# A change to a kernel

A Trainium2 kernel in raw Bass. Each change is traced through the code before it is run; then its result is given, and at the end why.

## The inputs

From the reference program:

~~~python
kernel_name = 'mk_decoder_preln_d2_seqx_r8_2c9508'
~~~

The reference program's inputs, by name, type and shape:

~~~text
x: float32 [32, 128, 128]
ctx_1024: float32 [32, 128, 128]
L0_attn_qkv_w: float32 [384, 128]
L0_attn_qkv_b: float32 [384]
L0_attn_out_w: float32 [128, 128]
L0_attn_out_b: float32 [128]
L0_attn_decay_alpha: float32 [16]
L0_xattn_Wq1: float32 [16, 128, 8]
L0_xattn_bq1: float32 [16, 8]
L0_xattn_Wk1: float32 [16, 128, 8]
L0_xattn_bk1: float32 [16, 8]
L0_xattn_Wv1: float32 [16, 128, 8]
L0_xattn_bv1: float32 [16, 8]
L0_xattn_Wo1: float32 [128, 128]
L0_xattn_bo1: float32 [128]
L0_xattn_Wq2: float32 [16, 128, 8]
L0_xattn_bq2: float32 [16, 8]
L0_xattn_Wk2: float32 [16, 128, 8]
L0_xattn_bk2: float32 [16, 8]
L0_xattn_Wv2: float32 [16, 128, 8]
L0_xattn_bv2: float32 [16, 8]
L0_xattn_Wo2: float32 [128, 128]
L0_xattn_bo2: float32 [128]
L0_ffn_gate_w: float32 [8, 128]
L0_ffn_gate_b: float32 [8]
L0_ffn_w1: float32 [8, 128, 512]
L0_ffn_b1: float32 [8, 512]
L0_ffn_w2: float32 [8, 512, 128]
L0_ffn_b2: float32 [8, 128]
L1_attn_Wq: float32 [8, 8]
L1_attn_Wk: float32 [8, 8]
L1_attn_Wv: float32 [8, 8]
L1_attn_W_out: float32 [128, 128]
L1_attn_b_out: float32 [128]
L1_ffn_Wg: float32 [128, 8]
L1_ffn_bg: float32 [8]
L1_ffn_W1: float32 [8, 128, 512]
L1_ffn_b1: float32 [8, 512]
L1_ffn_W2: float32 [8, 512, 128]
L1_ffn_b2: float32 [8, 128]
~~~

## The kernel

This version passes the check below. Parts that the changes do not touch are left out, as marked.

~~~python
from contextlib import ExitStack, contextmanager
import numpy as np
import concourse.bass as bass
from concourse import mybir
ALU = mybir.AluOpType
ACT = mybir.ActivationFunctionType
AX = mybir.AxisListType
F32 = mybir.dt.float32
BF16 = mybir.dt.bfloat16
U32 = mybir.dt.uint32
P = 128
NSEQ = 32
H = 16
HD = 8
GS = 2
NG = NSEQ // GS
GT = GS * P
RING = 4
HB = 4
NB = H // HB
EPS = 1e-5
DECAY = 0.9
NE = 8
FF = 512
FC = FF // P
CAP = 640
TB = 8
BT = NSEQ * P // TB
Q_PART = (0, 0, 0, 1, 1, 2)
K_PART = (0, 1, 2, 0, 1, 0)
PAIRS = len(Q_PART)
ROWS_QK = PAIRS * HD
ROWS_ALL = ROWS_QK + 2
def wait(eng, sem, count, most=None, unit=1):
    if isinstance(count, int):
        if most is not None:
            count = min(count, most)
        if count <= 0:
            return
    eng.wait_ge(sem, count * unit)
def settle(eng, passed):
    eng.sem_inc(passed, 1)
@contextmanager
def semaphores(nc):
    taken = []
    def take(name):
        taken.append(nc.alloc_semaphore(name))
        return taken[-1]
    yield take
    nc.clear_and_free_semaphores(taken)
    nc.all_engine_barrier()
def attention_stage(nc, name, X, w, scale, extra, q_from_h, kv_dram, h_out, hT, const, x_dram=None):
    with semaphores(nc) as take, ExitStack() as ctx:
        def sb(n, shape, dt=F32):
            return ctx.enter_context(nc.sbuf_tensor(f"{name}_{n}", shape, dt))
        def psum(n, shape):
            return ctx.enter_context(nc.psum_tensor(f"{name}_{n}", shape, F32))
        def sem(n):
            return take(f"{name}_{n}")
        own_kv = kv_dram is None
        ps_s = psum("ps_s", [P, 2, 512])
        ps_t = psum("ps_t", [P, 2, 512])
        ps_o = psum("ps_o", [P, NB, P])
        ps_x = psum("ps_x", [P, 512])
        ps_q = psum("ps_q", [P, 512])
        ps_e = psum("ps_e", [P, 512])
        wq, wk, wv, wo = (sb(k, [P, P]) for k in ("wq", "wk", "wv", "wo"))
        bq, bk = sb("bq", [P, 1]), sb("bk", [P, 1])
        bqs = sb("bqs", [P, 1])
# ... lines 70 to 74 left out
        vareps = sb("vareps", [P, GS])
        rstd = sb("rstd", [P, GS])
        xnT = sb("xnT", [P, GT])
        qf, kf = sb("qf", [P, GT]), sb("kf", [P, GT])
        rest = sb("rest", [P, GT])
        qp, kp = sb("qp", [P, 3, GT], BF16), sb("kp", [P, 3, GT], BF16)
        qst = sb("qst", [ROWS_ALL, RING, H, GT], BF16)
        kst = sb("kst", [ROWS_ALL, RING, H, GT], BF16)
        v1 = sb("v1", [P, RING, GS, H, 32])
        mx = sb("mx", [P, 2, H])
        mp = sb("mp", [H, 2, 2, P], BF16)
        pt = sb("pt", [P, NB, HB * P])
        osb = sb("osb", [P, GS, NB * P])
        rden = sb("rden", [P, H])
        on = sb("on", [P, GS, P])
        oT = sb("oT", [P, GT])
        passed_pool, passed_dve, passed_sync = sem("passed_pool"), sem("passed_dve"), sem("passed_sync")
        w_in = sem("w_in")
        bias_ready = sem("bias_ready")
        set_up = sem("set_up")
        in_dma = [sem(f"in_dma{k}") for k in range(6 if x_dram is not None else 2)]
        stats_a, stats_ready, var_ready, rstd_ready = sem("stats_a"), sem("stats_ready"), sem("var_ready"), sem("rstd_ready")
        xn_ready, xtr_done, xT_ready = sem("xn_ready"), sem("xtr_done"), sem("xT_ready")
        q_done, k_done, v_done = sem("q_done"), sem("k_done"), sem("v_done")
        qf_ready, kf_ready, v_ready = sem("qf_ready"), sem("kf_ready"), sem("v_ready")
        part, q_split, k_split = sem("part"), sem("q_split"), sem("k_split")
        stack_dma = [sem(f"stack_dma{k}") for k in range(RING)]
        s_ready, s_max = sem("s_ready"), sem("s_max")
        mtr_done, m_hi, m_split = sem("mtr_done"), sem("m_hi"), sem("m_split")
        m_dma = [sem(f"m_dma{k}") for k in range(2)]
        t_ready, p_ready, pv_done = sem("t_ready"), sem("p_ready"), sem("pv_done")
        o_copied, otr_done, den_ready, o_normed = sem("o_copied"), sem("otr_done"), sem("den_ready"), sem("o_normed")
        ontr_done, oT_ready, oproj_done, biased, x_done = sem("ontr_done"), sem("oT_ready"), sem("oproj_done"), sem("biased"), sem("x_done")
        N_W = 4 + (2 if w["bq"] is not None else 0) + (1 if w["bv"] is not None else 0) + 1
        def schedule(eng, body, engines_loop):
            for i in range(-4, 1):
                body(eng, i, i % RING, i // RING)
            with engines_loop(0, 3) as lap:
                for t in range(1, 1 + RING):
                    body(eng, lap * RING + t, t % RING, lap + t // RING)
            for i in range(1 + 3 * RING, NG + 1):
                body(eng, i, i % RING, i // RING)
        def wrap(g):
            return g if isinstance(g, int) else g % NG
        def seq_on(n):
            return not isinstance(n, int) or 0 <= n < NSEQ
        def group_on(g):
            return not isinstance(g, int) or 0 <= g < NG
        block = ctx.enter_context(nc.Block())
        @block.sync
        def _(sync):
            for tile, key in ((wq, "wq"), (wk, "wk"), (wv, "wv"), (wo, "wo")):
                sync.dma_start(tile[:, :], w[key]).then_inc(w_in, 16)
            if w["bq"] is not None:
                sync.dma_start(bq[:, :], w["bq"]).then_inc(w_in, 16)
                sync.dma_start(bk[:, :], w["bk"]).then_inc(w_in, 16)
            if w["bv"] is not None:
                sync.dma_start(bv[:, :], w["bv"].partition_broadcast(P)).then_inc(w_in, 16)
            if h_out:
                sync.dma_start(bo_col[:, :], w["bo"].rearrange("(a b) -> a b", b=1)).then_inc(w_in, 16)
            else:
                sync.dma_start(bo[:, :], w["bo"].partition_broadcast(P)).then_inc(w_in, 16)
            if x_dram is not None:
                for g in range(NG):
                    sync.dma_start(X[:, GS * g:GS * (g + 1), :],
                                   x_dram[GS * g:GS * (g + 1)].rearrange("s t d -> t s d")).then_inc(in_dma[min(g, 5)], 16)
            sync.wait_ge(set_up, 2)
            def body(sync, i, r, lap):
                p1, p2 = i + 4, i + 3
                if not own_kv and group_on(p1):
                    wait(sync, xtr_done, p1 - 1)
                    settle(sync, passed_sync)
                    sync.dma_start(xn[:, r % 2, :, :], kv_dram[bass.ds(wrap(p1) * GS, GS)].rearrange("s t d -> t s d")).then_inc(in_dma[r % 2], 16)
                if seq_on(2 * i + 2):
                    max_rows(sync, 2 * i + 2, 0, (r + 1) % RING)
                if group_on(p2):
                    slot = (r + 3) % RING
                    wait(sync, t_ready, (p2 - RING + 1) * GS * NB)
                    settle(sync, passed_sync)
                    wait(sync, q_split, p2 + 1)
                    for k in range(PAIRS):
                        sync.dma_start(qst[HD * k:HD * (k + 1), slot, :, :], qp[:, Q_PART[k], :]).then_inc(stack_dma[slot], 16)
                if seq_on(2 * i + 3):
                    max_rows(sync, 2 * i + 3, 1, (r + 1) % RING)
                if group_on(p2):
                    wait(sync, k_split, p2 + 1)
                    for k in range(PAIRS):
                        sync.dma_start(kst[HD * k:HD * (k + 1), slot, :, :], kp[:, K_PART[k], :]).then_inc(stack_dma[slot], 16)
            def max_rows(sync, m, s, slot):
                wait(sync, m_split, m + 1)
                settle(sync, passed_sync)
                for k in range(2):
                    sync.dma_start(qst[ROWS_QK + k:ROWS_QK + k + 1, slot, :, s * P:(s + 1) * P],
                                   mp[:, s, k, :]).then_inc(m_dma[s], 16)
            schedule(sync, body, sync.Fori)
        @block.gpsimd
        def _(pool):
            nc.gpsimd.memset(v1[:, :, :, :, :], 0.0).then_inc(part, 1)
            pool.wait_ge(part, 1)
            nc.gpsimd.memset(v1[:, :, :, :, HD:HD + 1], 1.0).then_inc(set_up, 1)
            pool.wait_ge(set_up, 1)
            nc.gpsimd.memset(kst[32:ROWS_ALL, :, :, :], 1.0).then_inc(set_up, 1)
            def split(pool, src, dst, ready, done, g, n0):
                wait(pool, ready, g + 1)
                settle(pool, passed_pool)
                nc.gpsimd.tensor_copy(dst[:, 0, :], src[:, :]).then_inc(part, 1)
                wait(pool, part, n0 + 1)
                nc.gpsimd.tensor_tensor(rest[:, :], src[:, :], dst[:, 0, :], ALU.subtract).then_inc(part, 1)
                wait(pool, part, n0 + 2)
                settle(pool, passed_pool)
                nc.gpsimd.tensor_copy(dst[:, 1, :], rest[:, :]).then_inc(part, 1)
                wait(pool, part, n0 + 3)
                nc.gpsimd.tensor_tensor(dst[:, 2, :], rest[:, :], dst[:, 1, :], ALU.subtract).then_inc(done, 1)
            def body(pool, i, r, lap):
                p1, p2 = i + 4, i + 3
                if group_on(p2):
                    prev = (r + 2) % RING
                    wait(pool, stack_dma[prev], lap + (r + 2) // RING + 1, unit=16 * 2 * PAIRS)
                    wait(pool, k_split, p2)
                    split(pool, qf, qp, qf_ready, q_split, p2, 1 + 6 * p2)
                    wait(pool, q_split, p2 + 1)
                    split(pool, kf, kp, kf_ready, k_split, p2, 1 + 6 * p2 + 3)
                if own_kv and group_on(p1):
                    wait(pool, stats_ready, p1 + 1)
                    settle(pool, passed_pool)
                    nc.gpsimd.tensor_scalar(vareps[:, :], stat[:, :, 1], EPS, None, ALU.add).then_inc(var_ready, 1)
                    wait(pool, var_ready, p1 + 1)
                    nc.gpsimd.tensor_tensor(rstd[:, :], vareps[:, :], const["minus_half"][:, 0:GS], ALU.pow).then_inc(rstd_ready, 1)
            schedule(pool, body, pool.Fori)
        @block.vector
        def _(dve):
            dve.wait_ge(w_in, 16 * N_W)
            if w["bq"] is not None:
                dve.tensor_scalar(bqs[:, :], bq[:, :], scale, None, ALU.mult).then_inc(bias_ready, 1)
            dve.wait_ge(set_up, 2)
            def smax(dve, m, s, c):
                wait(dve, s_ready, m * NB + c + 1)
                if c == 0:
                    wait(dve, mtr_done, m - 1)
                dve.tensor_reduce(mx[:, s, HB * c:HB * (c + 1)], ps_s[:, c % 2, :].rearrange("q (h k) -> q h k", h=HB),
                                  AX.X, ALU.max).then_inc(s_max, 1)
            def msplit(dve, m, s, uses):
                wait(dve, mtr_done, m + 1)
                wait(dve, m_dma[s], uses, unit=32)
                dve.tensor_scalar(mp[:, s, 0, :], ps_q[0:H, 0:P], -1.0, None, ALU.mult).then_inc(m_hi, 1)
                wait(dve, m_hi, m + 1)
                dve.scalar_tensor_tensor(out=mp[:, s, 1, :], in0=ps_q[0:H, 0:P], scalar=-1.0, in1=mp[:, s, 0, :],
                                         op0=ALU.mult, op1=ALU.subtract).then_inc(m_split, 1)
            def normalise(dve, n, s):
                wait(dve, otr_done, n + 1)
                heads = ps_e[:, :].rearrange("q (h e) -> q h e", e=32)
                dve.reciprocal(rden[:, :], heads[:, :, HD:HD + 1].rearrange("q h e -> q (h e)")).then_inc(den_ready, 1)
                wait(dve, den_ready, n + 1)
                dve.tensor_tensor(on[:, s, :].rearrange("q (h e) -> q h e", e=HD), heads[:, :, 0:HD],
                                  rden[:, :].unsqueeze(2).to_broadcast([P, H, HD]), ALU.mult).then_inc(o_normed, 1)
            def body(dve, i, r, lap):
                p1, p2 = i + 4, i + 3
                for s in range(GS):
                    m = 2 * i + 3 + s
                    for c in range(NB):
                        if seq_on(m):
                            smax(dve, m, (1 + s) % 2, c)
                        at = (s, c)
                        if at == (0, 0) and seq_on(2 * i - 2):
                            normalise(dve, 2 * i - 2, 0)
                        if at == (0, 1) and seq_on(2 * i + 2):
                            msplit(dve, 2 * i + 2, 0, i + 1)
                        if at == (0, 2) and own_kv and group_on(p1):
                            if x_dram is not None:
                                if isinstance(p1, int) and p1 < 5:
                                    dve.wait_ge(in_dma[p1], 16)
                                if isinstance(p1, int) and p1 == 4:
                                    dve.wait_ge(in_dma[5], 16 * (NG - 5))
                            wait(dve, xn_ready, GS * p1)
                            for j in range(GS):
                                dve.bn_stats(stat6[:, j, :], X[:, bass.ds(wrap(p1) * GS + j, 1), :].rearrange("t s d -> t (s d)")).then_inc(stats_a, 1)
                            for j in range(GS):
                                wait(dve, stats_a, GS * p1 + j + 1)
                                settle(dve, passed_dve)
                                op = dve.bn_aggr(stat[:, j, :], stat6[:, j, :])
                            op.then_inc(stats_ready, 1)
                        if at == (0, 3) and seq_on(2 * i - 1):
                            normalise(dve, 2 * i - 1, 1)
                        if at == (1, 0) and own_kv and group_on(p1):
                            wait(dve, rstd_ready, p1 + 1)
                            wait(dve, xtr_done, p1 - 1)
                            for j in range(GS):
                                dve.tensor_scalar(xn[:, r % 2, j, :], X[:, bass.ds(wrap(p1) * GS + j, 1), :].rearrange("t s d -> t (s d)"),
                                                  stat[:, j, 0:1], rstd[:, j:j + 1], ALU.subtract, ALU.mult).then_inc(xn_ready, 1)
                        if at == (1, 1) and seq_on(2 * i + 3):
                            msplit(dve, 2 * i + 3, 1, i + 1)
                        if at == (1, 1) and group_on(p2):
                            wait(dve, v_done, p2 + 1)
                            wait(dve, pv_done, (p2 - RING + 1) * GS * NB)
                            out = v1[:, (r + 3) % RING, :, :, 0:HD]
                            vals = ps_x[:, 0:GT].rearrange("t (s h e) -> t s h e", s=GS, e=HD)
                            if w["bv"] is not None:
                                for j in range(GS):
                                    op = dve.tensor_tensor(out[:, j], vals[:, j], bv[:, :].rearrange("t (h e) -> t h e", e=HD), ALU.add)
                            else:
                                op = dve.tensor_copy(out, vals)
                            op.then_inc(v_ready, 1)
                        if at == (1, 2) and group_on(i - 1) and not h_out:
                            g = i - 1
                            wait(dve, oproj_done, g + 1)
                            res = ps_e[:, 0:GT].rearrange("t (s d) -> t s d", s=GS)
                            dve.tensor_tensor(res, res, bo[:, :].unsqueeze(1).to_broadcast([P, GS, P]), ALU.add).then_inc(biased, 1)
                            wait(dve, biased, g + 1)
                            xg = X[:, bass.ds(g * GS, GS), :]
                            dve.tensor_tensor(xg, xg, res, ALU.add).then_inc(x_done, 1)
            schedule(dve, body, dve.Fori)
        @block.scalar
        def _(act):
            act.wait_ge(w_in, 16 * N_W)
            if w["bq"] is not None:
                act.wait_ge(bias_ready, 1)
            def exp_bank(act, n, c):
                wait(act, t_ready, n * NB + c + 1)
                wait(act, pv_done, (n - 1) * NB + c + 1)
                nc.scalar.activation(pt[:, c, :], ps_t[:, c % 2, :], ACT.Exp).then_inc(p_ready, 1)
            def copy_o(act, n, s):
                wait(act, pv_done, (n + 1) * NB)
                wait(act, otr_done, n - 1)
                nc.scalar.activation(osb[:, s, :], ps_o[:, :, :].rearrange("p b q -> p (b q)"), ACT.Identity).then_inc(o_copied, 1)
            def body(act, i, r, lap):
                p1, p2 = i + 4, i + 3
                for s in range(GS):
                    n = 2 * i + s
                    for c in range(NB):
                        if seq_on(n):
                            exp_bank(act, n, c)
                        at = (s, c)
                        if at == (0, 0) and seq_on(2 * i - 1):
                            copy_o(act, 2 * i - 1, 1)
                        if at == (0, 1) and group_on(p2):
                            wait(act, q_done, p2 + 1)
                            wait(act, q_split, p2)
                            nc.scalar.activation(qf[:, :], ps_q[:, 0:GT], ACT.Identity, scale=scale,
                                                 **({"bias": bqs[:, :]} if w["bq"] is not None else {})).then_inc(qf_ready, 1)
                        if at == (0, 3) and group_on(p2):
                            wait(act, k_done, p2 + 1)
                            wait(act, k_split, p2)
                            nc.scalar.activation(kf[:, :], ps_q[:, 0:GT], ACT.Identity,
                                                 **({"bias": bk[:, :]} if w["bq"] is not None else {})).then_inc(kf_ready, 1)
                        if at == (1, 0) and seq_on(2 * i):
                            copy_o(act, 2 * i, 0)
                        if at == (1, 1) and group_on(i - 1):
                            wait(act, ontr_done, i)
                            wait(act, oproj_done, i - 1)
                            nc.scalar.activation(oT[:, :], ps_e[:, 0:GT], ACT.Identity).then_inc(oT_ready, 1)
                        if at == (1, 2) and group_on(i - 1) and h_out:
                            wait(act, oproj_done, i)
                            nc.scalar.activation(hT[:, bass.ds((i - 1) * GT, GT)], ps_e[:, 0:GT], ACT.Identity,
                                                 bias=bo_col[:, :]).then_inc(x_done, 1)
                        if at == (1, 3) and group_on(p1):
                            wait(act, xtr_done, p1 + 1)
                            wait(act, v_done, p1)
                            nc.scalar.activation(xnT[:, :], ps_x[:, 0:GT], ACT.Identity).then_inc(xT_ready, 1)
            schedule(act, body, act.Fori)
        @block.tensor
        def _(pe):
            pe.wait_ge(w_in, 16 * N_W)
            def scores(pe, m, s, c, slot, uses):
                wait(pe, s_max, m * NB + c - 1)
                if c == 0:
                    wait(pe, stack_dma[slot], uses, unit=16 * 2 * PAIRS)
                if extra == "alibi":
                    pe.matmul(ps_s[:, c % 2, :], const["dist"][:, :], const["slope"][:, 0, HB * c:HB * (c + 1), :],
                              start=True, stop=False, skip_group_check=True)
                if extra == "causal":
                    pe.matmul(ps_s[:, c % 2, :], const["ident16"][:, :], const["mask_qk"][:, :, :],
                              start=True, stop=False, skip_group_check=True)
                for j in range(HB):
                    h = HB * c + j
                    op = pe.matmul(ps_s[:, c % 2, j * P:(j + 1) * P], qst[0:ROWS_QK, slot, h, s * P:(s + 1) * P],
                                   kst[0:ROWS_QK, slot, h, s * P:(s + 1) * P], start=extra is None, stop=True, skip_group_check=extra is not None)
                op.then_inc(s_ready, 1)
            def scores_t(pe, n, s, c, slot, i):
                wait(pe, p_ready, n * NB + c - 1)
                if c == 0:
                    wait(pe, m_dma[s], i + 1, unit=32)
                if extra == "alibi":
                    for k in range(3):
                        pe.matmul(ps_t[:, c % 2, :], const["dist"][:, :], const["slope"][:, k, HB * c:HB * (c + 1), :],
                                  start=k == 0, stop=False, skip_group_check=True)
                if extra == "causal":
                    pe.matmul(ps_t[:, c % 2, :], const["ident16"][:, :], const["mask_kq"][:, :, :],
                              start=True, stop=False, skip_group_check=True)
                for j in range(HB):
                    h = HB * c + j
                    op = pe.matmul(ps_t[:, c % 2, j * P:(j + 1) * P], kst[0:ROWS_ALL, slot, h, s * P:(s + 1) * P],
                                   qst[0:ROWS_ALL, slot, h, s * P:(s + 1) * P], start=extra is None, stop=True, skip_group_check=extra is not None)
                op.then_inc(t_ready, 1)
            def weigh(pe, n, s, c, slot, g):
                wait(pe, p_ready, n * NB + c + 1)
                if c == 0:
                    wait(pe, o_copied, n)
                    wait(pe, v_ready, g + 1)
                for j in range(HB):
                    op = pe.matmul(ps_o[32 * j:32 * (j + 1), c, :], v1[:, slot, s, HB * c + j, :],
                                   pt[:, c, j * P:(j + 1) * P], start=True, stop=True, tile_position=(0, 32 * j))
                op.then_inc(pv_done, 1)
            def body(pe, i, r, lap):
                p1, p2 = i + 4, i + 3
                for s in range(GS):
                    m, n = 2 * i + 3 + s, 2 * i + s
                    m_slot = (r + 1 + s) % RING
                    for c in range(NB):
# ... lines 383 to 391 left out
                        if at == (0, 0) and group_on(p2):
                            wait(pe, xT_ready, p2 + 1)
                            wait(pe, m_split, 2 * i + 2, NSEQ)
                            wait(pe, kf_ready, p2)
                            src = hT[:, bass.ds(p2 * GT, GT)] if q_from_h else xnT[:, :]
                            pe.matmul(ps_q[:, 0:GT], wq[:, :], src, start=True, stop=True).then_inc(q_done, 1)
                        if at == (0, 1) and seq_on(2 * i + 2):
                            transpose_max(pe, 2 * i + 2, 0, i)
                        if at == (0, 2) and group_on(p2):
                            wait(pe, m_split, 2 * i + 3, NSEQ)
                            wait(pe, qf_ready, p2 + 1)
                            pe.matmul(ps_q[:, 0:GT], wk[:, :], xnT[:, :], start=True, stop=True).then_inc(k_done, 1)
                        if at == (0, 2) and seq_on(2 * i - 1):
                            transpose_out(pe, 2 * i - 1, 1)
# ... lines 406 to 425 left out
                        if at == (1, 2) and group_on(p1):
                            if own_kv:
                                wait(pe, xn_ready, GS * (p1 + 1))
                            else:
                                wait(pe, in_dma[r % 2], 2 * lap + r // 2 + 3, unit=16)
                            wait(pe, v_ready, p1)
                            for j in range(GS):
                                op = pe.transpose(ps_x[:, j * P:(j + 1) * P], xn[:, r % 2, j, :], const["ident"][:, :])
                            op.then_inc(xtr_done, 1)
                        if at == (1, 3) and seq_on(2 * i):
                            wait(pe, x_done, i)
                            transpose_out(pe, 2 * i, 0)
            def transpose_max(pe, m, s, i):
                wait(pe, s_max, (m + 1) * NB)
                wait(pe, m_split, m)
                wait(pe, qf_ready if s == 0 else kf_ready, i + 4, NG)
                pe.transpose(ps_q[0:H, 0:P], mx[:, s, :], const["ident"][:, :]).then_inc(mtr_done, 1)
            def transpose_out(pe, n, s):
                wait(pe, o_copied, n + 1)
                wait(pe, o_normed, n)
                for b in range(NB):
                    op = pe.transpose(ps_e[:, b * P:(b + 1) * P], osb[:, s, b * P:(b + 1) * P], const["ident"][:, :])
                op.then_inc(otr_done, 1)
            schedule(pe, body, pe.Fori)
def setup_stage(nc, const, c, alpha):
    with semaphores(nc) as take, ExitStack() as ctx:
        def sb(n, shape, dt=F32):
            return ctx.enter_context(nc.sbuf_tensor(f"set_{n}", shape, dt))
        def sem(n):
            return take(f"set_{n}")
        dist, mask_qk, mask_kq = sb("dist", [P, P]), sb("mqk", [P, P]), sb("mkq", [P, P])
# ... lines 457 to 459 left out
        part, rest = sb("part", [P, 3, H], BF16), sb("rest", [P, 2, H])
# ... lines 461 to 463 left out
        def _(sync):
            sync.dma_start(const["ident"][:, :], c["ident"]).then_inc(landed, 16)
            sync.dma_start(dist[:, :], c["dist"]).then_inc(landed, 16)
            sync.dma_start(mask_qk[:, :], c["mask"]).then_inc(landed, 16)
            sync.dma_start(mask_kq[:, :], c["mask_t"]).then_inc(landed, 16)
            sync.dma_start(a[:, :], alpha.partition_broadcast(P)).then_inc(landed, 16)
            sync.wait_ge(landed, 80)
        @block.scalar
        def _(act):
            act.wait_ge(step, 1)
            nc.scalar.activation(low[:, :], neg[:, :], ACT.Exp).then_inc(act_step, 1)
            act.wait_ge(act_step, 1)
            nc.scalar.activation(neg[:, :], low[:, :], ACT.Ln, bias=1.0).then_inc(act_step, 1)
        @block.vector
        def _(dve):
            dve.memset(const["minus_half"][:, :], -0.5)
            dve.wait_ge(landed, 80)
            n = 0
            def then(op):
                nonlocal n
                n += 1
                op.then_inc(step, 1)
                dve.wait_ge(step, n)
            then(dve.scalar_tensor_tensor(out=neg[:, :], in0=a[:, :], scalar=-1.0, in1=a[:, :], op0=ALU.mult, op1=ALU.min))
            then(dve.tensor_scalar(pos[:, :], a[:, :], 0.0, None, ALU.max))
            dve.wait_ge(act_step, 2)
            then(dve.scalar_tensor_tensor(out=slope[:, :], in0=pos[:, :], scalar=-1.0, in1=neg[:, :], op0=ALU.mult, op1=ALU.subtract))
            then(dve.tensor_copy(part[:, 0, :], slope[:, :]))
            then(dve.tensor_tensor(rest[:, 0, :], slope[:, :], part[:, 0, :], ALU.subtract))
            then(dve.tensor_copy(part[:, 1, :], rest[:, 0, :]))
            then(dve.tensor_tensor(part[:, 2, :], rest[:, 0, :], part[:, 1, :], ALU.subtract))
            then(dve.tensor_copy(const["ident16"][:, :], const["ident"][:, :]))
            for k in range(3):
                then(dve.tensor_tensor(const["slope"][:, k, :, :], const["ident16"][:, :].unsqueeze(1).to_broadcast([P, H, P]),
                                       part[:, k, :].unsqueeze(2).to_broadcast([P, H, P]), ALU.mult))
            then(dve.tensor_copy(const["dist"][:, :], dist[:, :]))
            then(dve.tensor_copy(const["mask_qk"][:, :, :], mask_qk[:, :].unsqueeze(1).to_broadcast([P, HB, P])))
            then(dve.tensor_copy(const["mask_kq"][:, :, :], mask_kq[:, :].unsqueeze(1).to_broadcast([P, HB, P])))
def decay_stage(nc, X, ctx_dram, const, weights_dram):
    Q = 4
    with semaphores(nc) as take, ExitStack() as ctx:
        def sb(n, shape, dt=F32):
            return ctx.enter_context(nc.sbuf_tensor(f"decay_{n}", shape, dt))
# ... lines 507 to 513 left out
        ps_r = ctx.enter_context(nc.psum_tensor("decay_ps_r", [P, 2, Q * P], F32))
# ... lines 515 to 518 left out
        N = NSEQ // Q
        @block.sync
        def _(sync):
            sync.dma_start(weights[:, :], weights_dram).then_inc(w_in, 16)
            for g in range(N):
                wait(sync, squared, g - 1)
                sync.dma_start(c[:, g % 2, :, :], ctx_dram[Q * g:Q * (g + 1)].rearrange("s t d -> t s d")).then_inc(c_in[g % 2], 16)
        @block.scalar
        def _(act):
            for g in range(N):
                act.wait_ge(c_in[g % 2], 16 * (g // 2 + 1))
                wait(act, r_ready, g - 1)
                nc.scalar.activation(sq[:, g % 2, :], c[:, g % 2, :, :].rearrange("t s d -> t (s d)"), ACT.Square).then_inc(squared, 1)
        @block.tensor
        def _(pe):
            pe.wait_ge(w_in, 16)
            for g in range(N):
                wait(pe, squared, g + 1)
                wait(pe, multiplied, g - 1)
                pe.matmul(ps_r[:, g % 2, :], weights[:, :], sq[:, g % 2, :], start=True, stop=True).then_inc(r_ready, 1)
        @block.gpsimd
        def _(pool):
            for g in range(N):
                pool.wait_ge(stats_ready, g + 1)
                nc.gpsimd.tensor_scalar(vareps[:, :], stat[:, :, 1], EPS, None, ALU.add).then_inc(var_ready, 1)
                pool.wait_ge(var_ready, g + 1)
                nc.gpsimd.tensor_tensor(rstd[:, :], vareps[:, :], const["minus_half"][:, 0:Q], ALU.pow).then_inc(rstd_ready, 1)
        @block.vector
        def _(dve):
            for g in range(N):
                for j in range(Q):
                    dve.bn_stats(stat6[:, j, :], X[:, Q * g + j, :]).then_inc(stats_a, 1)
                wait(dve, xn_ready, Q * g)
                for j in range(Q):
                    dve.wait_ge(stats_a, Q * g + j + 1)
                    op = dve.bn_aggr(stat[:, j, :], stat6[:, j, :])
                op.then_inc(stats_ready, 1)
                dve.wait_ge(rstd_ready, g + 1)
                wait(dve, multiplied, g)
                for j in range(Q):
                    dve.tensor_scalar(xn[:, j, :], X[:, Q * g + j, :], stat[:, j, 0:1], rstd[:, j:j + 1],
                                      ALU.subtract, ALU.mult).then_inc(xn_ready, 1)
                dve.wait_ge(xn_ready, Q * (g + 1))
                dve.wait_ge(r_ready, g + 1)
                wait(dve, added, g)
                dve.tensor_tensor(prod[:, :, :], xn[:, :, :], ps_r[:, g % 2, :].rearrange("t (s d) -> t s d", s=Q), ALU.mult).then_inc(multiplied, 1)
                dve.wait_ge(multiplied, g + 1)
                dve.tensor_tensor(X[:, Q * g:Q * (g + 1), :], X[:, Q * g:Q * (g + 1), :], prod[:, :, :], ALU.add).then_inc(added, 1)
def ffn_stage(nc, name, X, w, const, top2):
    Q = 4
    N = NSEQ // Q
    with semaphores(nc) as take, ExitStack() as ctx:
        def sb(n, shape, dt=F32):
            return ctx.enter_context(nc.sbuf_tensor(f"{name}_{n}", shape, dt))
        def psum(n, shape):
            return ctx.enter_context(nc.psum_tensor(f"{name}_{n}", shape, F32))
        def sem(n):
            return take(f"{name}_{n}")
        w1, w2 = sb("w1", [P, NE, FF]), sb("w2", [P, NE, FC, P])
# ... lines 578 to 607 left out
        NPAIR = NE * TB
        @block.sync
        def _(sync):
            for tile, key in ((wg, "wg"), (tri, "tri"), (b1, "b1"), (b2, "b2")):
                sync.dma_start(tile[:, :] if len(tile.shape) == 2 else tile[:, :, :], w[key]).then_inc(w_in, 16)
            sync.dma_start(bg[:, :], w["bg"].partition_broadcast(P)).then_inc(w_in, 16)
            sync.dma_start(low[:, :, :].rearrange("p a b -> p (a b)"), w["low"].partition_broadcast(P)).then_inc(w_in, 16)
            sync.dma_start(w1[:, :, :], w["w1"].rearrange("e d f -> d e f")).then_inc(e_in, 16)
            for e in range(NE):
                sync.dma_start(w2[:, e, :, :], w["w2"][e].rearrange("(c f) d -> f c d", f=P)).then_inc(e_in, 16)
        @block.gpsimd
        def _(pool):
            for g in range(N):
                pool.wait_ge(stats_ready, g + 1)
                nc.gpsimd.tensor_scalar(vareps[:, :], stat[:, :, 1], EPS, None, ALU.add).then_inc(var_ready, 1)
                pool.wait_ge(var_ready, g + 1)
                nc.gpsimd.tensor_tensor(rstd[:, :], vareps[:, :], const["minus_half"][:, 0:Q], ALU.pow).then_inc(rstd_ready, 1)
        @block.tensor
        def _(pe):
            pe.wait_ge(w_in, 96)
            for g in range(N):
                pe.wait_ge(xn_ready, Q * (g + 1))
                wait(pe, xT_ready, g)
                for j in range(Q):
                    op = pe.transpose(ps_x[:, j * P:(j + 1) * P], xn[:, j, :], const["ident"][:, :])
                op.then_inc(xtr_done, 1)
                pe.wait_ge(xT_ready, g + 1)
                wait(pe, lg_ready, g)
                for j in range(Q):
                    at = (Q * g + j) * P
                    op = pe.matmul(ps_g[:, j * NE:(j + 1) * NE], xnT[:, at:at + P], wg[:, :], start=True, stop=True)
                op.then_inc(lg_done, 1)
            if not top2:
                pe.wait_ge(step, 100)
                pe.matmul(ps_c[:, :], tri16[:, :], best16[:, :, :].rearrange("t s e -> t (s e)"), start=True, stop=True)
                pe.matmul(ps_n[:, :], ones16[:, :], best16[:, :, :].rearrange("t s e -> t (s e)"), start=True, stop=True).then_inc(counted, 1)
            pe.wait_ge(gate_ready, 1)
            for g in range(N):
                wait(pe, gT_ready, g)
                for j in range(Q):
                    op = pe.transpose(ps_x[0:NE, j * P:(j + 1) * P], gate[:, Q * g + j, :], const["ident"][:, :])
                op.then_inc(gtr_done, 1)
                pe.wait_ge(gT_ready, g + 1)
                wait(pe, b2_added, g - 1)
                for j in range(Q):
                    op = pe.matmul(ps_y[:, g % 2, j * P:(j + 1) * P], gateT[:, Q * g + j, :], b2[:, :], start=True, stop=True)
                op.then_inc(b2_done, 1)
            pe.wait_ge(b2_added, N)
            pe.wait_ge(e_in, 16 * (1 + NE))
            def hidden(t, e, b):
                for c in range(FC):
                    wait(pe, h_ready, t * FC + c - 1)
                    pe.matmul(ps_h[:, c % 2, :], w1[:, e, c * P:(c + 1) * P], xnT[:, b * BT:(b + 1) * BT],
                              start=True, stop=True).then_inc(h_done, 1)
            def output(t, e):
                wait(pe, h_ready, (t + 1) * FC)
                wait(pe, y_added, (t - 1) * Q)
                for j in range(Q):
                    for c in range(FC):
                        op = pe.matmul(ps_y[:, t % 2, j * P:(j + 1) * P], hid[:, t % 2, c, j * P:(j + 1) * P], w2[:, e, c, :],
                                       start=c == 0, stop=c == FC - 1)
                op.then_inc(y_done, 1)
            for t in range(NPAIR):
                hidden(t, t // TB, t % TB)
                if t:
                    output(t - 1, (t - 1) // TB)
            output(NPAIR - 1, NE - 1)
        @block.scalar
        def _(act):
            for g in range(N):
                act.wait_ge(xtr_done, g + 1)
                nc.scalar.activation(xnT[:, g * Q * P:(g + 1) * Q * P], ps_x[:, :], ACT.Identity).then_inc(xT_ready, 1)
            act.wait_ge(step, 101)
            nc.scalar.activation(ex[:, :, :], ex[:, :, :], ACT.Exp).then_inc(ex_ready, 1)
            for g in range(N):
                act.wait_ge(gtr_done, g + 1)
                nc.scalar.activation(gateT[:, Q * g:Q * (g + 1), :].rearrange("e s t -> e (s t)"), ps_x[0:NE, :], ACT.Identity).then_inc(gT_ready, 1)
            act.wait_ge(w_in, 96)
            for t in range(NPAIR):
                for c in range(FC):
                    act.wait_ge(h_done, t * FC + c + 1)
                    wait(act, y_done, t - 1)
                    nc.scalar.activation(hid[:, t % 2, c, :], ps_h[:, c % 2, :], ACT.Gelu if top2 else ACT.Relu,
                                         bias=b1[:, t // TB, c:c + 1]).then_inc(h_ready, 1)
        @block.vector
        def _(dve):
            for g in range(N):
# ... lines 695 to 703 left out
                for j in range(Q):
                    dve.tensor_scalar(xn[:, j, :], X[:, Q * g + j, :], stat[:, j, 0:1], rstd[:, j:j + 1],
                                      ALU.subtract, ALU.mult).then_inc(xn_ready, 1)
                dve.wait_ge(w_in, 96)
                dve.wait_ge(lg_done, g + 1)
# ... lines 709 to 712 left out
            def then(op, by=1):
                nonlocal n
                n += by
                op.then_inc(step, by)
                dve.wait_ge(step, n)
# ... lines 718 to 764 left out
            for t in range(NPAIR):
# ... lines 766 to 768 left out
                for j in range(Q):
                    q = b * Q + j
                    dve.scalar_tensor_tensor(out=X[:, q, :], in0=ps_y[:, t % 2, j * P:(j + 1) * P], scalar=gate[:, q, e:e + 1],
                                             in1=X[:, q, :], op0=ALU.mult, op1=ALU.add).then_inc(y_added, 1)
def store_stage(nc, X, out):
    with semaphores(nc) as take, ExitStack() as ctx:
        stored = take("stored")
        block = ctx.enter_context(nc.Block())
        @block.sync
        def _(sync):
            sync.dma_start(out.rearrange("s t d -> t s d"), X[:, :, :]).then_inc(stored, 16)
            sync.wait_ge(stored, 16)
FFN_KEYS = ("wg", "bg", "w1", "b1", "w2", "b2")
def decoder(nc, a, out, stages=99):
    with ExitStack() as ctx:
        def sb(n, shape, dt=F32):
            return ctx.enter_context(nc.sbuf_tensor(n, shape, dt))
        X = sb("X", [P, NSEQ, P])
        const = {"ident": sb("ident", [P, P]), "ident16": sb("ident16", [P, P], BF16), "minus_half": sb("minus_half", [P, 8])}
        with ExitStack() as layer0:
            def sb0(n, shape, dt=F32):
                return layer0.enter_context(nc.sbuf_tensor(n, shape, dt))
# ... lines 791 to 798 left out
            def weights(stage):
                return {k: a.get(f"{stage}_{k}") for k in names}
# ... lines 801 to 816 left out
    def by_dim(wt):
        return wt.reshape(-1, H, HD).swapaxes(1, 2).reshape(-1, P)
# ... lines 819 to 855 left out
def kernel(**inputs):
    import concourse.bacc as _bacc
    from concourse.bass_utils import run_bass_kernel_spmd as _run
    nc = _bacc.Bacc("TRN2", target_bir_lowering=False, num_devices=1)
    arrays, args = {}, {}
    for name, a in lay_out(inputs).items():
        arrays[f"in_{name}"] = a
        args[name] = nc.dram_tensor(f"in_{name}", a.shape, mybir.dt.from_np(a.dtype), kind="ExternalInput").ap()
    out = nc.dram_tensor("out", (NSEQ, P, P), F32, kind="ExternalOutput").ap()
    decoder(nc, args, out)
    r = _run(nc, [arrays], core_ids=[0])
    return r.results[0]["out"]
~~~

## The check

Each version is built for the chip and then run in the instruction-level simulator with its race detector on. The run must end, and the outputs must be finite and agree with the reference within bounds. A version can fail by a data race, a semaphore race, a deadlock, NaN or inf, wrong values, a read of memory that it has not written, or a refusal by the build. The simulator fills memory that was never written with NaN and refuses most reads of bytes that still belong to an earlier tile.

## Change 1, to the kernel above

~~~diff
--- before.py
+++ after.py
@@ -30,7 +30,7 @@
 K_PART = (0, 1, 2, 0, 1, 0)
 PAIRS = len(Q_PART)
 ROWS_QK = PAIRS * HD
-ROWS_ALL = ROWS_QK + 2
+ROWS_MAX = P - 2
 def wait(eng, sem, count, most=None, unit=1):
     if isinstance(count, int):
         if most is not None:
@@ -78,11 +78,12 @@
         qf, kf = sb("qf", [P, GT]), sb("kf", [P, GT])
         rest = sb("rest", [P, GT])
         qp, kp = sb("qp", [P, 3, GT], BF16), sb("kp", [P, 3, GT], BF16)
-        qst = sb("qst", [ROWS_ALL, RING, H, GT], BF16)
-        kst = sb("kst", [ROWS_ALL, RING, H, GT], BF16)
+        qst = sb("qst", [P, RING, H, GT], BF16)
+        kst = sb("kst", [P, RING, H, GT], BF16)
         v1 = sb("v1", [P, RING, GS, H, 32])
         mx = sb("mx", [P, 2, H])
-        mp = sb("mp", [H, 2, 2, P], BF16)
+        mp = sb("mp", [P, 2, 2, H], BF16)
+        mpT = sb("mpT", [2 * H, 2, P], BF16)
         pt = sb("pt", [P, NB, HB * P])
         osb = sb("osb", [P, GS, NB * P])
         rden = sb("rden", [P, H])
@@ -100,7 +101,7 @@
         part, q_split, k_split = sem("part"), sem("q_split"), sem("k_split")
         stack_dma = [sem(f"stack_dma{k}") for k in range(RING)]
         s_ready, s_max = sem("s_ready"), sem("s_max")
-        mtr_done, m_hi, m_split = sem("mtr_done"), sem("m_hi"), sem("m_split")
+        mtr_done, m_hi, m_parts, m_split = sem("mtr_done"), sem("m_hi"), sem("m_parts"), sem("m_split")
         m_dma = [sem(f"m_dma{k}") for k in range(2)]
         t_ready, p_ready, pv_done = sem("t_ready"), sem("p_ready"), sem("pv_done")
         o_copied, otr_done, den_ready, o_normed = sem("o_copied"), sem("otr_done"), sem("den_ready"), sem("o_normed")
@@ -138,7 +139,7 @@
                 for g in range(NG):
                     sync.dma_start(X[:, GS * g:GS * (g + 1), :],
                                    x_dram[GS * g:GS * (g + 1)].rearrange("s t d -> t s d")).then_inc(in_dma[min(g, 5)], 16)
-            sync.wait_ge(set_up, 2)
+            sync.wait_ge(set_up, 3)
             def body(sync, i, r, lap):
                 p1, p2 = i + 4, i + 3
                 if not own_kv and group_on(p1):
@@ -163,63 +164,60 @@
             def max_rows(sync, m, s, slot):
                 wait(sync, m_split, m + 1)
                 settle(sync, passed_sync)
-                for k in range(2):
-                    sync.dma_start(qst[ROWS_QK + k:ROWS_QK + k + 1, slot, :, s * P:(s + 1) * P],
-                                   mp[:, s, k, :]).then_inc(m_dma[s], 16)
+                sync.dma_start(qst[ROWS_MAX:P, slot, :, s * P:(s + 1) * P], mpT[:, s, :]).then_inc(m_dma[s], 16)
             schedule(sync, body, sync.Fori)
         @block.gpsimd
         def _(pool):
-            nc.gpsimd.memset(v1[:, :, :, :, :], 0.0).then_inc(part, 1)
+            nc.gpsimd.memset(v1[:, :, :, :, :].bitcast(U32), 0).then_inc(part, 1)
             pool.wait_ge(part, 1)
-            nc.gpsimd.memset(v1[:, :, :, :, HD:HD + 1], 1.0).then_inc(set_up, 1)
-            pool.wait_ge(set_up, 1)
-            nc.gpsimd.memset(kst[32:ROWS_ALL, :, :, :], 1.0).then_inc(set_up, 1)
+            nc.gpsimd.memset(v1[:, :, :, :, HD:HD + 1], 1.0).then_inc(part, 1)
+            pool.wait_ge(part, 2)
+            nc.gpsimd.memset(kst[:, 0:2, :, :], 1.0).then_inc(set_up, 1)
             def split(pool, src, dst, ready, done, g, n0):
                 wait(pool, ready, g + 1)
-                settle(pool, passed_pool)
-                nc.gpsimd.tensor_copy(dst[:, 0, :], src[:, :]).then_inc(part, 1)
-                wait(pool, part, n0 + 1)
                 nc.gpsimd.tensor_tensor(rest[:, :], src[:, :], dst[:, 0, :], ALU.subtract).then_inc(part, 1)
+                nc.gpsimd.tensor_tensor(dst[:, 1, :], src[:, :], dst[:, 0, :], ALU.subtract).then_inc(part, 1)
                 wait(pool, part, n0 + 2)
-                settle(pool, passed_pool)
-                nc.gpsimd.tensor_copy(dst[:, 1, :], rest[:, :]).then_inc(part, 1)
-                wait(pool, part, n0 + 3)
                 nc.gpsimd.tensor_tensor(dst[:, 2, :], rest[:, :], dst[:, 1, :], ALU.subtract).then_inc(done, 1)
             def body(pool, i, r, lap):
                 p1, p2 = i + 4, i + 3
-                if group_on(p2):
-                    prev = (r + 2) % RING
-                    wait(pool, stack_dma[prev], lap + (r + 2) // RING + 1, unit=16 * 2 * PAIRS)
-                    wait(pool, k_split, p2)
-                    split(pool, qf, qp, qf_ready, q_split, p2, 1 + 6 * p2)
-                    wait(pool, q_split, p2 + 1)
-                    split(pool, kf, kp, kf_ready, k_split, p2, 1 + 6 * p2 + 3)
                 if own_kv and group_on(p1):
                     wait(pool, stats_ready, p1 + 1)
                     settle(pool, passed_pool)
                     nc.gpsimd.tensor_scalar(vareps[:, :], stat[:, :, 1], EPS, None, ALU.add).then_inc(var_ready, 1)
                     wait(pool, var_ready, p1 + 1)
                     nc.gpsimd.tensor_tensor(rstd[:, :], vareps[:, :], const["minus_half"][:, 0:GS], ALU.pow).then_inc(rstd_ready, 1)
+                if group_on(p2):
+                    wait(pool, k_split, p2)
+                    split(pool, qf, qp, qf_ready, q_split, p2, 2 + 4 * p2)
+                    wait(pool, q_split, p2 + 1)
+                    split(pool, kf, kp, kf_ready, k_split, p2, 4 + 4 * p2)
             schedule(pool, body, pool.Fori)
         @block.vector
         def _(dve):
+            dve.memset(qst[:, :, :, :].bitcast(U32), 0).then_inc(set_up, 1)
+            dve.memset(kst[:, 2:4, :, :], 1.0).then_inc(set_up, 1)
             dve.wait_ge(w_in, 16 * N_W)
             if w["bq"] is not None:
                 dve.tensor_scalar(bqs[:, :], bq[:, :], scale, None, ALU.mult).then_inc(bias_ready, 1)
-            dve.wait_ge(set_up, 2)
+            dve.wait_ge(part, 2)
             def smax(dve, m, s, c):
                 wait(dve, s_ready, m * NB + c + 1)
                 if c == 0:
-                    wait(dve, mtr_done, m - 1)
+                    wait(dve, m_parts, m - 1)
                 dve.tensor_reduce(mx[:, s, HB * c:HB * (c + 1)], ps_s[:, c % 2, :].rearrange("q (h k) -> q h k", h=HB),
                                   AX.X, ALU.max).then_inc(s_max, 1)
-            def msplit(dve, m, s, uses):
+            def msplit(dve, m, s):
+                wait(dve, s_max, (m + 1) * NB)
+                wait(dve, mtr_done, m - 1)
+                dve.tensor_scalar(mp[:, s, 0, :], mx[:, s, :], -1.0, None, ALU.mult).then_inc(m_hi, 1)
+                wait(dve, m_hi, m + 1)
+                dve.scalar_tensor_tensor(out=mp[:, s, 1, :], in0=mx[:, s, :], scalar=-1.0, in1=mp[:, s, 0, :],
+                                         op0=ALU.mult, op1=ALU.subtract).then_inc(m_parts, 1)
+            def mcopy(dve, m, s, uses):
                 wait(dve, mtr_done, m + 1)
-                wait(dve, m_dma[s], uses, unit=32)
-                dve.tensor_scalar(mp[:, s, 0, :], ps_q[0:H, 0:P], -1.0, None, ALU.mult).then_inc(m_hi, 1)
-                wait(dve, m_hi, m + 1)
-                dve.scalar_tensor_tensor(out=mp[:, s, 1, :], in0=ps_q[0:H, 0:P], scalar=-1.0, in1=mp[:, s, 0, :],
-                                         op0=ALU.mult, op1=ALU.subtract).then_inc(m_split, 1)
+                wait(dve, m_dma[s], uses, unit=16)
+                dve.tensor_copy(mpT[:, s, :], ps_q[0:2 * H, 0:P // 2].bitcast(BF16)).then_inc(m_split, 1)
             def normalise(dve, n, s):
                 wait(dve, otr_done, n + 1)
                 heads = ps_e[:, :].rearrange("q (h e) -> q h e", e=32)
@@ -237,9 +235,11 @@
                         at = (s, c)
                         if at == (0, 0) and seq_on(2 * i - 2):
                             normalise(dve, 2 * i - 2, 0)
-                        if at == (0, 1) and seq_on(2 * i + 2):
-                            msplit(dve, 2 * i + 2, 0, i + 1)
-                        if at == (0, 2) and own_kv and group_on(p1):
+                        if at == (0, 0) and seq_on(2 * i + 2):
+                            msplit(dve, 2 * i + 2, 0)
+                        if at == (0, 2) and seq_on(2 * i + 2):
+                            mcopy(dve, 2 * i + 2, 0, i + 1)
+                        if at == (0, 1) and own_kv and group_on(p1):
                             if x_dram is not None:
                                 if isinstance(p1, int) and p1 < 5:
                                     dve.wait_ge(in_dma[p1], 16)
@@ -261,8 +261,10 @@
                             for j in range(GS):
                                 dve.tensor_scalar(xn[:, r % 2, j, :], X[:, bass.ds(wrap(p1) * GS + j, 1), :].rearrange("t s d -> t (s d)"),
                                                   stat[:, j, 0:1], rstd[:, j:j + 1], ALU.subtract, ALU.mult).then_inc(xn_ready, 1)
-                        if at == (1, 1) and seq_on(2 * i + 3):
-                            msplit(dve, 2 * i + 3, 1, i + 1)
+                        if at == (1, 0) and seq_on(2 * i + 3):
+                            msplit(dve, 2 * i + 3, 1)
+                        if at == (1, 2) and seq_on(2 * i + 3):
+                            mcopy(dve, 2 * i + 3, 1, i + 1)
                         if at == (1, 1) and group_on(p2):
                             wait(dve, v_done, p2 + 1)
                             wait(dve, pv_done, (p2 - RING + 1) * GS * NB)
@@ -296,6 +298,8 @@
                 wait(act, pv_done, (n + 1) * NB)
                 wait(act, otr_done, n - 1)
                 nc.scalar.activation(osb[:, s, :], ps_o[:, :, :].rearrange("p b q -> p (b q)"), ACT.Identity).then_inc(o_copied, 1)
+            def parts_free(act, p2, r, lap):
+                wait(act, stack_dma[(r + 2) % RING], lap + (r + 2) // RING + 1, unit=16 * 2 * PAIRS)
             def body(act, i, r, lap):
                 p1, p2 = i + 4, i + 3
                 for s in range(GS):
@@ -309,13 +313,18 @@
                         if at == (0, 1) and group_on(p2):
                             wait(act, q_done, p2 + 1)
                             wait(act, q_split, p2)
-                            nc.scalar.activation(qf[:, :], ps_q[:, 0:GT], ACT.Identity, scale=scale,
-                                                 **({"bias": bqs[:, :]} if w["bq"] is not None else {})).then_inc(qf_ready, 1)
+                            parts_free(act, p2, r, lap)
+                            for dst in (qf[:, :], qp[:, 0, :]):
+                                op = nc.scalar.activation(dst, ps_q[:, 0:GT], ACT.Identity, scale=scale,
+                                                          **({"bias": bqs[:, :]} if w["bq"] is not None else {}))
+                            op.then_inc(qf_ready, 1)
                         if at == (0, 3) and group_on(p2):
                             wait(act, k_done, p2 + 1)
                             wait(act, k_split, p2)
-                            nc.scalar.activation(kf[:, :], ps_q[:, 0:GT], ACT.Identity,
-                                                 **({"bias": bk[:, :]} if w["bq"] is not None else {})).then_inc(kf_ready, 1)
+                            for dst in (kf[:, :], kp[:, 0, :]):
+                                op = nc.scalar.activation(dst, ps_q[:, 0:GT], ACT.Identity,
+                                                          **({"bias": bk[:, :]} if w["bq"] is not None else {}))
+                            op.then_inc(kf_ready, 1)
                         if at == (1, 0) and seq_on(2 * i):
                             copy_o(act, 2 * i, 0)
                         if at == (1, 1) and group_on(i - 1):
@@ -346,13 +355,13 @@
                               start=True, stop=False, skip_group_check=True)
                 for j in range(HB):
                     h = HB * c + j
-                    op = pe.matmul(ps_s[:, c % 2, j * P:(j + 1) * P], qst[0:ROWS_QK, slot, h, s * P:(s + 1) * P],
-                                   kst[0:ROWS_QK, slot, h, s * P:(s + 1) * P], start=extra is None, stop=True, skip_group_check=extra is not None)
+                    op = pe.matmul(ps_s[:, c % 2, j * P:(j + 1) * P], qst[0:ROWS_MAX, slot, h, s * P:(s + 1) * P],
+                                   kst[0:ROWS_MAX, slot, h, s * P:(s + 1) * P], start=extra is None, stop=True, skip_group_check=extra is not None)
                 op.then_inc(s_ready, 1)
             def scores_t(pe, n, s, c, slot, i):
                 wait(pe, p_ready, n * NB + c - 1)
                 if c == 0:
-                    wait(pe, m_dma[s], i + 1, unit=32)
+                    wait(pe, m_dma[s], i + 1, unit=16)
                 if extra == "alibi":
                     for k in range(3):
                         pe.matmul(ps_t[:, c % 2, :], const["dist"][:, :], const["slope"][:, k, HB * c:HB * (c + 1), :],
@@ -362,8 +371,8 @@
                               start=True, stop=False, skip_group_check=True)
                 for j in range(HB):
                     h = HB * c + j
-                    op = pe.matmul(ps_t[:, c % 2, j * P:(j + 1) * P], kst[0:ROWS_ALL, slot, h, s * P:(s + 1) * P],
-                                   qst[0:ROWS_ALL, slot, h, s * P:(s + 1) * P], start=extra is None, stop=True, skip_group_check=extra is not None)
+                    op = pe.matmul(ps_t[:, c % 2, j * P:(j + 1) * P], kst[:, slot, h, s * P:(s + 1) * P],
+                                   qst[:, slot, h, s * P:(s + 1) * P], start=extra is None, stop=True, skip_group_check=extra is not None)
                 op.then_inc(t_ready, 1)
             def weigh(pe, n, s, c, slot, g):
                 wait(pe, p_ready, n * NB + c + 1)
@@ -436,10 +445,10 @@
                             wait(pe, x_done, i)
                             transpose_out(pe, 2 * i, 0)
             def transpose_max(pe, m, s, i):
-                wait(pe, s_max, (m + 1) * NB)
+                wait(pe, m_parts, m + 1)
                 wait(pe, m_split, m)
                 wait(pe, qf_ready if s == 0 else kf_ready, i + 4, NG)
-                pe.transpose(ps_q[0:H, 0:P], mx[:, s, :], const["ident"][:, :]).then_inc(mtr_done, 1)
+                pe.transpose(ps_q[0:2 * H, 0:P // 2].bitcast(BF16), mp[:, s, :, :].rearrange("q k h -> q (k h)"), const["ident16"][:, :]).then_inc(mtr_done, 1)
             def transpose_out(pe, n, s):
                 wait(pe, o_copied, n + 1)
                 wait(pe, o_normed, n)
~~~

### Trace

1. The hunks in order.
   - `ROWS_MAX = 126` replaces `ROWS_ALL = 50`.
   - `qst`/`kst` get 128 partitions; `mp` becomes [128,2,2,16]; `mpT` [32,2,128] is new.
   - `m_parts` is new, and sync waits `set_up` 3.
   - `max_rows` is one DMA into rows 126:128.
   - Pool start: `v1` memsets count on `part`; `kst` slots 0 and 1 become 1.0.
   - `split` loses its two copies; Pool does statistics before splits and drops its `stack_dma` wait.
   - Vector: memsets of `qst` and `kst` slots 2 and 3, a wait on `part` 2, `msplit` from `mx`, new `mcopy`, moved steps.
   - Scalar: `parts_free`, and two activations each for q and k.
   - Tensor: 126 and 128 contraction rows, `m_dma` unit 16, bf16 transpose into `ps_q`.

2. Are all stacked rows defined? Rows 0:48 come from the twelve stack DMAs per slot. The Vector memset zeroes all of `qst`; the two `kst` memsets cover slots 0:2 and 2:4 on every partition with 1.0. In `scores`, rows 48:126 add 0 times 1. In `scores_t` the same rows add 0, and rows 126:128 add 1 times the negative maximum parts. No unwritten byte reaches either product.

3. Can a memset land after a stack DMA? `set_up` gets one increment from Pool and two from Vector, total 3, and sync waits for exactly 3 before `schedule`. No subset meets it. Pool waits `part` 2 after both `v1` memsets, and Vector waits `part` 2 before its first `v1` write. Later `part` increments only raise it, and Pool is its only incrementer.

4. Do the `part` counts fit? It starts at 2. Each `split` adds 2, so a group adds 4. Group 0: q starts at 2 and waits 4; k has n0 = 4 and waits 6. Group 7: q has n0 = 30, waits 32; k waits 34. Group 15: n0 = 62 and 64, waits 64 and 66; 2 + 64 = 66 is the total. The two subtracts need only `src` and `dst[:, 0]`; the third needs both results and comes after the wait. `rest` is rewritten only after `q_split` p2+1, or `k_split` p2 for the next group. Both subtracts compute the same difference, one rounded to bf16, so the parts keep their values.

5. Who writes `qp[:, 0, :]` and `kp[:, 0, :]`? The second activation of each pair, which carries `qf_ready` or `kf_ready`. The `qf` write is the one before it on the same engine; the Trainium skill states that Scalar's queue is strict FIFO, though queue order alone is not completion. The pair writes different buffers, so no read-after-write exists between them; `for j in range(GS)` on Vector likewise signals only on the last `bv` addition. Whether the last Scalar increment covers the first write is the residual risk: in-order completion on one pipeline supports it.

6. Does removing Pool's `stack_dma` wait expose the parts? `parts_free` takes its place. At i=-3, r=1, lap=-1: slot 3, count 0, no wait. At i=-2, r=2, lap=-1: slot 0, count 1, that is 192 for group 0. At i=4, r=0, lap=1: slot 2, count 2, groups 2 and 6. At i=12, r=0, lap=3: slot 2, count 4, group 14. 192 equals twelve DMAs of 16, q and k together. Pool's writes to parts 1 and 2 follow `qf_ready`/`kf_ready`, hence this wait; the k activation is later on Scalar. Pool's reads are covered by `q_split` p2 and `k_split` p2.

7. The maximum path by hand. `smax` for m=2i+2 fills `mx[:, 0]` in trip i-1. `msplit` at (0,0) of trip i waits `s_max` (m+1)*4, then `mtr_done` m-1, which protects the last transpose of this `mp` half. `m_hi` m+1 orders the second part. The next `smax` of that half is m+2, waiting `m_parts` m+1: exactly this split. For m=0 the back waits vanish; for m=31, `s_max` is 128, all banks. The second half works at (1,0) with the same differences.

8. Is the transpose legal? Input and output are both bf16; `ps_q[0:32, 0:64]` viewed as bf16 is [32,128], 256 bytes per partition. The Trainium skill allows a transpose to write the input dtype uncast, and says 2-byte outputs go in word pairs; a unit-step even run of 128 at an aligned start is the correct form. `ident16` is outside the layer scope and written by `then(dve.tensor_copy(const["ident16"]...` in setup. Vector reads bf16 PSUM and writes SBUF, also legal.

9. Row order of the max DMA: input columns are `(k h)`, so `mpT` partition is 16k+h. The destination is [2,16,128], 4096 elements against 32*128, giving row 126+k, head h. `m_dma` gains 16 per sequence: `scores_t` n=2i waits 16(i+1), and `mcopy` m=2i+2 waits 16(i+1), the previous uses of its half. At i=-1 the latter is 0. These agree.

10. `ps_q` conflicts: q matmul waits `m_split` 2i+2 and `kf_ready` p2. Scalar reads twice, then `qf_ready` p2+1 releases the transpose; `mcopy` follows `mtr_done`; the k matmul follows `m_split` 2i+3; the second transpose follows `kf_ready`. Every reader is finished before the next writer.

11. Cycles? Pool in trip i now waits for statistics at Vector (0,1). Vector needs its (0,0) and (0,1) scores, built from group i+1 stacked in trip i-2, not this trip's splits. `parts_free` in trip i needs the k stack of group i+2, sent in sync trip i-1 after `m_split` 2i+2, from `mcopy` at Vector (1,2) of trip i-1. That needs `kf_ready` of trip i-1, already issued at Scalar (0,3). Tensor (0,1) needs `m_parts` from Vector (0,0) and `qf_ready` from Scalar (0,1); Vector reaches `mcopy` at (0,2) once score bank 2 is done. The printed waits point backwards. Lines 383 to 391 and 406 to 425, partly in `body`, are left out; the placement of scores there is not shown.

12. Statistics moved to (0,1): `wait(dve, xn_ready, GS * p1)` still protects `stat`, and `rstd_ready` is still waited at (1,0). SBUF shrinks: `mp` from 1024 to 128 bytes, `mpT` adds 512.

13. No fault stands. The riskiest new access is Scalar's write of the parts that sync's DMAs read, closed by `wait(act, stack_dma[(r + 2) % RING], ...)`; next is the paired activation under one increment. The forecast is a pass.

Verdict before the run: it passes the check (chance of passing: 83 in 100).

### Result

The version passed the check.

## Why change 1 passed

A near version failed with a semaphore race:

~~~text
SemaphoreRace: Pool (I-387) waits for semaphore $105 alibi_set_up >= 1, which can be met by DVE (I-575) (incremented it to 1) and also by Pool (I-385) (incremented it to 3): on hardware the wait may pass after either.
~~~

From that version to this one:

~~~diff
--- before.py
+++ after.py
@@ -140,5 +140,5 @@
                     sync.dma_start(X[:, GS * g:GS * (g + 1), :],
                                    x_dram[GS * g:GS * (g + 1)].rearrange("s t d -> t s d")).then_inc(in_dma[min(g, 5)], 16)
-            sync.wait_ge(set_up, 4)
+            sync.wait_ge(set_up, 3)
             def body(sync, i, r, lap):
                 p1, p2 = i + 4, i + 3
@@ -171,6 +171,6 @@
             nc.gpsimd.memset(v1[:, :, :, :, :].bitcast(U32), 0).then_inc(part, 1)
             pool.wait_ge(part, 1)
-            nc.gpsimd.memset(v1[:, :, :, :, HD:HD + 1], 1.0).then_inc(set_up, 1)
-            pool.wait_ge(set_up, 1)
+            nc.gpsimd.memset(v1[:, :, :, :, HD:HD + 1], 1.0).then_inc(part, 1)
+            pool.wait_ge(part, 2)
             nc.gpsimd.memset(kst[:, 0:2, :, :], 1.0).then_inc(set_up, 1)
             def split(pool, src, dst, ready, done, g, n0):
@@ -190,7 +190,7 @@
                 if group_on(p2):
                     wait(pool, k_split, p2)
-                    split(pool, qf, qp, qf_ready, q_split, p2, 1 + 4 * p2)
+                    split(pool, qf, qp, qf_ready, q_split, p2, 2 + 4 * p2)
                     wait(pool, q_split, p2 + 1)
-                    split(pool, kf, kp, kf_ready, k_split, p2, 3 + 4 * p2)
+                    split(pool, kf, kp, kf_ready, k_split, p2, 4 + 4 * p2)
             schedule(pool, body, pool.Fori)
         @block.vector
@@ -201,5 +201,5 @@
             if w["bq"] is not None:
                 dve.tensor_scalar(bqs[:, :], bq[:, :], scale, None, ALU.mult).then_inc(bias_ready, 1)
-            dve.wait_ge(set_up, 4)
+            dve.wait_ge(part, 2)
             def smax(dve, m, s, c):
                 wait(dve, s_ready, m * NB + c + 1)
~~~

The weak place is the start-up handshake, because `qst` and part of `kst` are now filled by Vector while Pool fills the rest. Both engines increment `set_up`.

In the near version Pool's `memset(v1[:, :, :, :, HD:HD + 1], 1.0)` incremented `set_up`, and Pool then ran `pool.wait_ge(set_up, 1)`. Vector's memset increment could meet that wait just as well. The message names this: Pool (I-387) could pass on DVE (I-575) or on Pool (I-385).

This version sends that increment to `part`, which only Pool raises, and waits with `pool.wait_ge(part, 2)`. `set_up` keeps one increment from Pool and two from Vector. Its only waiter is sync, at `set_up, 3`, the full total, so no partial set of increments can release it.

The moved increment shifts `part` by one, so the `split` offsets become `2 + 4 * p2` and `4 + 4 * p2`. The waits are 4 and 6 for group 0 and 64 and 66 for group 15, matching 2 + 64 increments. Vector's `dve.wait_ge(part, 2)` still orders its `v1` writes after both `v1` memsets.

The deciding rule comes from the message: a partial wait must not be satisfiable by an increment of another engine that is ordered neither after the wait nor after the increments that the wait counts.

On a chip. No chip run of this version is shown, and a pass in the simulator leaves that open.

The trace in hindsight. The forecast was right. Step 3 decided it: "`set_up` gets one increment from Pool and two from Vector, total 3", with Pool the only incrementer of `part`. Step 4 counted the shifted offsets correctly up to 66. Step 13 ranked the Scalar writes of the parts as the riskiest access, while the near version broke at the handshake that step 3 had closed. The run settles, for the simulator only, the doubt in step 5 about two activations under one increment and the bf16 transpose of step 8. Step 5's "in-order completion on one pipeline supports it" was partly a guess. Step 11 leaned on left-out lines of the Tensor `body`; the pass shows no deadlock there.

To carry over. When a second engine begins to increment a set-up semaphore, check every wait on it below the full total. When such an increment moves to another counter, recount that counter's later offsets.
